# A change to a kernel

A Trainium2 kernel in Tile for eight cores. Each change is traced through the code before it is run; then its result is given, and at the end why.

## The inputs

From the reference program:

~~~python
kernel_name = 'mk_seq_postln_d1_jaxref_r8_3d908b'
~~~

The reference program's inputs, by name, type and shape, before any split over the cores:

~~~text
L0_attn_x: bfloat16 [4, 1024, 128]
L0_attn_ln_w: bfloat16 [128]
L0_attn_ln_b: bfloat16 [128]
L0_attn_W_in: bfloat16 [128, 512]
L0_attn_conv_w: bfloat16 [256, 1, 4]
L0_attn_conv_b: bfloat16 [256]
L0_attn_W_xproj: bfloat16 [256, 136]
L0_attn_W_dt: bfloat16 [8, 256]
L0_attn_b_dt: bfloat16 [256]
L0_attn_A_log: bfloat16 [256, 64]
L0_attn_D: bfloat16 [256]
L0_attn_W_out: bfloat16 [256, 128]
L0_ffn_router_w: bfloat16 [4, 128, 4]
L0_ffn_router_b: bfloat16 [4, 4]
L0_ffn_ln_g: bfloat16 [4, 4, 128]
L0_ffn_ln_b: bfloat16 [4, 4, 128]
L0_ffn_w1: bfloat16 [4, 4, 128, 512]
L0_ffn_b1: bfloat16 [4, 4, 512]
L0_ffn_w2: bfloat16 [4, 4, 512, 128]
L0_ffn_b2: bfloat16 [4, 4, 128]
~~~

## The kernel

This version passes the check below.

~~~python
from contextlib import ExitStack
import concourse.bass as bass
import concourse.tile as tile
from concourse import mybir
from concourse.replica_groups import get_cc_xor_peer_info
DT = mybir.dt
F32, BF = DT.float32, DT.bfloat16
ALU = mybir.AluOpType
AF = mybir.ActivationFunctionType
AX = mybir.AxisListType
PSUM = bass.MemoryType.PSUM
T = 1024
NW = 34
TP = 1056
EPS = 1e-5
P8 = ("core_a", "core_b")
L0 = "L0_attn_"
LF = "L0_ffn_"
def input_shard_spec():
    return {
        L0 + "x": (P8, None, None),
        L0 + "W_dt": (None, "hbm"),
        L0 + "b_dt": ("hbm",),
        L0 + "A_log": ("hbm", None),
        L0 + "D": ("hbm",),
        L0 + "W_out": ("hbm", None),
    }
def _bc(ap, dim, n):
    a = [list(d) for d in ap.ap]
    a.insert(dim, [0, n])
    return bass.AP(ap.tensor, ap.offset, a)
def _ap(ap, dims):
    return bass.AP(ap.tensor, ap.offset, [list(ap.ap[0])] + [list(d) for d in dims])
def kernel(tc, ins, outs):
    nc = tc.nc
    out = outs[0]
    i = {k[len(L0):] if k.startswith(L0) else k[len(LF):]: v for k, v in ins.items() if k.startswith(L0)}
    f = {k[len(LF):]: v for k, v in ins.items() if k.startswith(LF)}
    V, S, G, PE, SY = nc.vector, nc.scalar, nc.gpsimd, nc.tensor, nc.sync
    with ExitStack() as es:
        cst = es.enter_context(tc.tile_pool(name="cst", bufs=1))
        big = es.enter_context(tc.tile_pool(name="big", bufs=1))
        wk = es.enter_context(tc.tile_pool(name="wk", bufs=2))
        pid = nc.partition_id()
        h = pid % 2
        man = ExitStack()
        man.enter_context(tc.manual_schedule(engines={mybir.EngineType.PE, mybir.EngineType.Activation,
                                                      mybir.EngineType.DVE, mybir.EngineType.Pool}))
        x_sb = big.tile([128, 8, 128], BF, name="x_sb")
        xv = i["x"][0].rearrange("(t p) m -> p t m", p=128)
        wxi = big.tile([128, 2, 128], BF, name="wxi")
        wz = big.tile([128, 128], BF, name="wz")
        cw = big.tile([128, 2, 512], BF, name="cw")
        wx = big.tile([128, 2, 136], BF, name="wx")
        wdt = cst.tile([8, 128], BF, name="wdt")
        pp = cst.tile([128, 6], BF, name="pp")
        wout = big.tile([128, 128], BF, name="wout")
        alog = big.tile([128, 64], BF, name="alog")
        Win = i["W_in"]
        cwf = i["conv_w"].rearrange("d o k -> o (d k)")
        def col(eng, k, src):
            eng.dma_start(out=pp[:, k : k + 1], in_=src.rearrange("(d o) -> d o", o=1))
        offs = [h * 128, (1 - h) * 128]
        NL = "natural_log_exp_and_others"
        S.preload_act_table_set(NL)
        SY.dma_start(out=x_sb[:, 0:2], in_=xv[:, 0:2])
        SY.dma_start(out=cw[:, 0, :], in_=cwf[:, bass.ds(offs[0] * 4, 512)].broadcast_to([128, 512]))
        SY.dma_start(out=wxi[:, 0, :], in_=Win[:, bass.ds(offs[0], 128)])
        col(S, 0, i["ln_w"])
        col(S, 1, i["ln_b"])
        SY.dma_start(out=cw[:, 1, :], in_=cwf[:, bass.ds(offs[1] * 4, 512)].broadcast_to([128, 512]))
        SY.dma_start(out=wxi[:, 1, :], in_=Win[:, bass.ds(offs[1], 128)])
        col(SY, 4, i["conv_b"][bass.ds(offs[0], 128)])
        SY.dma_start(out=alog[:], in_=i["A_log"][:, :])
        col(SY, 5, i["conv_b"][bass.ds(offs[1], 128)])
        SY.dma_start(out=wx[:, 0, :], in_=i["W_xproj"][bass.ds(offs[0], 128), :])
        SY.dma_start(out=wx[:, 1, :], in_=i["W_xproj"][bass.ds(offs[1], 128), :])
        SY.dma_start(out=wdt[:], in_=i["W_dt"][:, :])
        col(SY, 2, i["b_dt"])
        SY.dma_start(out=x_sb[:, 2:8], in_=xv[:, 2:8])
        SY.dma_start(out=wz[:], in_=Win[:, bass.ds(h * 128 + 256, 128)])
        col(SY, 3, i["D"])
        SY.dma_start(out=wout[:], in_=i["W_out"][:, :])
        ones = cst.tile([128, 128], BF, name="ones")
        V.memset(ones[:], 1.0)
        ident = cst.tile([128, 128], BF, name="ident")
        G.affine_select(out=ident[:], in_=ones[:], pattern=[[-1, 128]], base=0, channel_multiplier=1,
                        compare_op=ALU.is_equal, fill=0.0)
        ec = cst.tile([128, 6], F32, name="ec")
        V.memset(ec[:], -0.5)
        epst = cst.tile([128, 1], F32, name="epst")
        V.memset(epst[:], EPS)
        u = big.tile([128, 2, TP], BF, name="u")
        sz = big.tile([128, T], BF, name="sz")
        dl = big.tile([128, TP], BF, name="dl")
        dtu = big.tile([128, TP], BF, name="dtu")
        Cb = big.tile([128, TP, 2], BF, name="Cb")
        yg1 = big.tile([128, TP], BF, name="yg1")
        xnT = big.tile([128, 3 + T], BF, name="xnT")
        V.memset(xnT[:, 0:3], 0.0)
        V.memset(u[:, :, T:], 0.0)
        V.memset(dl[:, T:], 0.0)
        V.memset(dtu[:, T:], 0.0)
        mj = cst.tile([128, 8], F32, name="mj")
        V.reduce_sum(mj[:], ident[:].rearrange("p (g a) -> p a g", a=8), axis=AX.X)
        mg = cst.tile([128, 8], F32, name="mg")
        V.reduce_sum(mg[:], ident[:].rearrange("p (d g a) -> p g d a", d=2, g=8), axis=AX.XY)
        mdh = cst.tile([128, 2], F32, name="mdh")
        V.reduce_sum(mdh[:], ident[:].rearrange("p (d a) -> p d a", d=2), axis=AX.X)
        i64 = cst.tile([128, 64], F32, name="i64")
        V.reduce_sum(i64[:], ident[:].rearrange("p (d r) -> p r d", d=2), axis=AX.X)
        ei = cst.tile([128, 64], F32, name="ei")
        V.memset(ei[:, 32:33], 0.0)
        V.tensor_copy(ei[:, 0:32], i64[:, 0:32])
        V.tensor_copy(ei[:, 33:64], i64[:, 32:63])
        mwq = cst.tile([128, 4], F32, name="mwq")
        V.reduce_sum(mwq[:], ei[:].rearrange("p (w t) -> p w t", t=16), axis=AX.X)
        mtf = cst.tile([128, 16], F32, name="mtf")
        V.reduce_sum(mtf[:], ei[:].rearrange("p (w t) -> p t w", t=16), axis=AX.X)
        mt = cst.tile([128, 16], BF, name="mt")
        V.tensor_copy(mt[:], mtf[:])
        ms1 = cst.tile([128, 1], F32, name="ms1")
        V.tensor_scalar(ms1[:], i64[:, 0:1], -1.0, 1.0, op0=ALU.mult, op1=ALU.add)
        mB0 = cst.tile([128, 4, 2], BF, name="mB0")
        mB1 = cst.tile([128, 4, 2], BF, name="mB1")
        xo = big.tile([128, 4, 128], BF, name="xo")
        snd = big.tile([128, 4, 128], BF, name="snd")
        rcv = big.tile([128, 4, 128], BF, name="rcv")
        res = big.tile([128, 4, 128], BF, name="res")
        every = big.tile([128, 8, 4, 128], BF, name="every")
        dA = [big.tile([128, 2, 64, 32], F32, name=f"dA{k}") for k in range(2)]
        for k in range(2):
            G.memset(dA[k][:, :, :, 0:1], 0.0)
        G.memset(every[:], 0.0)
        ps = es.enter_context(tc.tile_pool(name="ps", bufs=1, space=PSUM))
        st = big.tile([128, 8, 6], F32, name="st")
        mv = big.tile([128, 8, 2], F32, name="mv")
        rstd = big.tile([128, 8], F32, name="rstd")
        def ln_stats(t0, t1):
            for t in range(t0, t1):
                V.bn_stats(st[:, t, :], x_sb[:, t, :])
            for t in range(t0, t1):
                V.bn_aggr(mv[:, t, :], st[:, t, :])
        def ln_hat(t0, t1, E):
            xh = big.tile([128, t1 - t0, 128], BF, name=f"xh{t0}")
            for t in range(t0, t1):
                E.tensor_scalar(xh[:, t - t0, :], x_sb[:, t, :], mv[:, t, 0:1], rstd[:, t : t + 1], op0=ALU.subtract, op1=ALU.mult)
            return xh
        def ln_turn(t0, t1, xh, tag, act):
            pt = ps.tile([128, 128 * (t1 - t0)], BF, name="pt", tag=tag)
            for t in range(t1 - t0):
                PE.transpose(pt[:, t * 128 : t * 128 + 128], xh[:, t, :], ident[:])
            dst = xnT[:, 3 + t0 * 128 : 3 + t1 * 128]
            if act:
                S.activation(dst, pt[:], AF.Identity, bias=ppf[:, 1:2], scale=ppf[:, 0:1])
            else:
                V.tensor_scalar(dst, pt[:], ppf[:, 0:1], ppf[:, 1:2], op0=ALU.mult, op1=ALU.add)
        wck = big.tile([128, 2, 4, 128], BF, name="wck")
        def fold(eng, q):
            eng.tensor_tensor(wck[:, q], _bc(wxi[:, q, :], 1, 4), cw[:, q, :].rearrange("p (d k) -> p k d", k=4), ALU.mult)
        def conv(cs, q, tag):
            n = cs.stop - cs.start
            pc = ps.tile([128, n], F32, name="pc", tag=tag, bufs=2 if tag == "d" else 1)
            for k in range(4):
                PE.matmul(pc[:], wck[:, q, k, :], xnT[:, cs.start + k : cs.stop + k], start=k == 0, stop=k == 3)
            return S.activation(u[:, q, cs], pc[:], AF.Silu, bias=ppf[:, 4 + q : 5 + q])
        def gatez(cs, tag):
            pz = ps.tile([128, cs.stop - cs.start], F32, name="pz", tag=tag, bufs=2 if tag == "d" else 1)
            PE.matmul(pz[:], wz[:], xnT[:, 3 + cs.start : 3 + cs.stop], start=True, stop=True)
            S.activation(sz[:, cs], pz[:], AF.Silu)
        drs = {}
        def delta_low(cs, E):
            n = cs.stop - cs.start
            pr = ps.tile([8, n], F32, name="pr", tag="m")
            for q in range(2):
                PE.matmul(pr[:], wx[:, q, 0:8], u[:, q, cs], start=q == 0, stop=q == 1)
            dr = wk.tile([8, n], BF, name=f"dr{cs.start}", bufs=1)
            (V.tensor_copy if E is V else S.copy)(dr[:], pr[:])
            drs[cs.start] = dr
        def delta_soft(cs, E, tag):
            n = cs.stop - cs.start
            pd = ps.tile([128, n], F32, name="pd", tag=tag)
            PE.matmul(pd[:], wdt[:], drs[cs.start][:], start=True, stop=True)
            xx = wk.tile([128, n], F32, name="xx")
            ab = wk.tile([128, n], F32, name="ab")
            S.activation(ab[:], pd[:], AF.Abs, bias=ppf[:, 2:3])
            if E is not V:
                S.activation(xx[:], pd[:], AF.Relu, bias=ppf[:, 2:3])
            S.activation(ab[:], ab[:], AF.Exp, scale=-1.0)
            S.activation(ab[:], ab[:], AF.Ln, bias=1.0)
            if E is V:
                V.tensor_scalar(xx[:], pd[:], ppf[:, 2:3], 0.0, op0=ALU.add, op1=ALU.max)
            E.tensor_tensor(dl[:, cs], xx[:], ab[:], ALU.add)
            E.tensor_tensor(dtu[:, cs], dl[:, cs], u[:, 0, cs], ALU.mult)
        def cproj(cs, tag):
            pC = ps.tile([128, cs.stop - cs.start], F32, name="pC", tag=tag)
            for q in range(2):
                PE.matmul(pC[:], wcx[:, q, :], u[:, q, cs], start=q == 0, stop=q == 1)
            for d in range(2):
                S.copy(Cb[d * 64 : d * 64 + 64, cs, d], pC[d * 64 : d * 64 + 64, :])
        c0 = slice(0, 256)
        ln_stats(0, 2)
        S.activation(rstd[:, 0:2], mv[:, 0:2, 1], AF.Ln, bias=epst[:, 0:1])
        S.activation(rstd[:, 0:2], rstd[:, 0:2], AF.Exp, scale=-0.5)
        nA = big.tile([128, 64], F32, name="nA")
        S.activation(nA[:], alog[:], AF.Exp)
        S.preload_act_table(AF.Silu)
        fold(V, 0)
        ppf = cst.tile([128, 6], F32, name="ppf")
        V.tensor_copy(ppf[:, 0:2], pp[:, 0:2])
        xh0 = ln_hat(0, 2, V)
        ln_turn(0, 2, xh0, "u0", False)
        fold(V, 1)
        V.tensor_copy(ppf[:, 4:6], pp[:, 4:6])
        Aw = big.tile([128, 8, 128], BF, name="Aw")
        Ad = big.tile([128, 2, 64], BF, name="Ad")
        for d in range(2):
            G.tensor_scalar(Ad[:, d, :], nA[:], mdh[:, d : d + 1], -1.0, op0=ALU.mult, op1=ALU.mult)
        for g in range(8):
            G.tensor_scalar(Aw[:, g, :], Ad[:].rearrange("p d n -> p (d n)"), mg[:, g : g + 1], None, op0=ALU.mult)
        conv(c0, 0, "d")
        first_silu = conv(c0, 1, "d")
        S.preload_act_table_set(NL)
        mjb = cst.tile([128, 8, 62], BF, name="mjb")
        V.tensor_copy(mjb[:], _bc(mj[:], 2, 62))
        V.tensor_tensor(mB0[:], _bc(mwq[:], 2, 2), _bc(mdh[:], 1, 4), ALU.mult)
        V.tensor_copy(ppf[:, 2:3], pp[:, 2:3])
        V.tensor_scalar(mB1[:], mB0[:], ms1[:], None, op0=ALU.mult)
        delta_low(c0, V)
        ln_stats(2, 8)
        G.tensor_scalar(rstd[:, 2:8], mv[:, 2:8, 1], EPS, None, op0=ALU.add)
        G.tensor_tensor(rstd[:, 2:8], rstd[:, 2:8], ec[:], ALU.pow)
        delta_soft(c0, V, "u0")
        xh1 = ln_hat(2, 8, G)
        wcx = big.tile([128, 2, 128], BF, name="wcx")
        for q in range(2):
            G.tensor_copy(wcx[:, q].rearrange("p (d n) -> p d n", d=2), _bc(wx[:, q, 72:136], 1, 2))
        Dd = cst.tile([128, 2, 2, 64], BF, name="Dd")
        w1p = big.tile([128, 16, 512], BF, name="w1p")
        w2 = big.tile([128, 16, 4, 128], BF, name="w2")
        lgr = big.tile([32, 128], BF, name="lgr")
        b1r = big.tile([128, 512], BF, name="b1r")
        b2r = big.tile([128, 512], BF, name="b2r")
        rw = big.tile([128, 4, 4], BF, name="rw")
        rwf = big.tile([128, 4, 4], F32, name="rwf")
        rb = big.tile([1, 16], BF, name="rb")
        rbf = big.tile([1, 16], F32, name="rbf")
        onef = big.tile([1, 128], F32, name="onef")
        G.memset(onef[:], 1.0)
        lgf = big.tile([128, 2, 16], F32, name="lgf")
        tri = big.tile([128, 4, 4], F32, name="tri")
        identf = cst.tile([128, 128], F32, name="identf")
        id2 = cst.tile([128, 128], BF, name="id2")
        def bd_rows(cp):
            t0 = 62 * cp
            pb = ps.tile([128, 128], F32, name="pb", tag="m", bufs=1)
            for d in range(2):
                for q in range(2):
                    PE.matmul(pb[d * 64 : d * 64 + 64, 0:64], u[:, q, t0 : t0 + 64], wx[:, q, 8:72], start=q == 0, stop=q == 1)
            for d in range(2):
                PE.matmul(pb[d * 64 : d * 64 + 64, 64:128], dtu[:, t0 : t0 + 64], ident[:, d * 64 : d * 64 + 64], start=True, stop=True)
            bd = wk.tile([128, 128], BF, name="bd")
            S.copy(bd[:], pb[:])
            return bd
        def spread_delta(cp, E):
            t0 = 62 * cp
            dB = wk.tile([128, 8, 62], BF, name="dB")
            E.tensor_tensor(dB[:], _bc(dl[:, t0 + 1 : t0 + 63], 1, 8), mjb[:], ALU.mult)
            return dB
        def spread_bd(cp, bd, E1, E2):
            lB = wk.tile([128, 4, 2, 64], BF, name="lB", bufs=3)
            mB = mB0 if cp == 0 else mB1
            E1.tensor_tensor(lB[:].rearrange("p a b n -> p (a b) n"), _bc(bd[:, 0:64], 1, 8),
                             _bc(mB[:].rearrange("p a b -> p (a b)"), 2, 64), ALU.mult)
            rD = wk.tile([128, 64, 16], BF, name="rD", bufs=3)
            for a, b in ((0, 32), (32, 64)) if E2 is V else ((0, 64),):
                E2.tensor_tensor(rD[:, a:b], _bc(bd[:, 64 + a : 64 + b], 2, 16), _bc(mt[:], 1, b - a), ALU.mult)
            return lB, rD
        def decay(cp, g, dB):
            pa = ps.tile([128, 8, 64], F32, name="pa", tag="d", bufs=2)
            PE.matmul(pa[:, :, 0:62], Aw[:, g, :], dB[:], start=True, stop=True)
            return S.activation(dA[cp % 2][:, :, g * 8 : g * 8 + 8, 1:32].rearrange("p w j s -> p j w s"),
                         pa[:, :, 0:62].rearrange("p j (w s) -> p j w s", w=2), AF.Exp)
        NC = 17
        dBs, LR = {}, {}
        dBs[0] = spread_delta(0, V)
        bd0 = bd_rows(0)
        LR[0] = spread_bd(0, bd0, V, V)
        dBs[1] = spread_delta(1, V)
        for g in range(4):
            decay(0, g, dBs[0])
        bd1 = bd_rows(1)
        LR[1] = spread_bd(1, bd1, G, G)
        G.memset(rcv[:], 0.0)
        G.memset(Cb[0:64, :, 1:2], 0.0)
        G.memset(Cb[64:128, :, 0:1], 0.0)
        G.tensor_copy(ppf[:, 3:4], pp[:, 3:4])
        for d in range(2):
            for w in range(2):
                G.tensor_scalar(Dd[:, d, w, :], i64[:], ppf[:, 3:4], mdh[:, d : d + 1], op0=ALU.mult, op1=ALU.mult)
        late = []
        late.append(SY.dma_start(out=xo[:], in_=i["x"][0].rearrange("(t r p) m -> p t r m", p=128, r=2)[:, :, bass.ds(h, 1), :].rearrange("p t r m -> p t (r m)")))
        G.memset(b1r[:], 0.0)
        G.memset(b2r[:], 0.0)
        late.append(SY.dma_start(out=lgr[0:16], in_=f["ln_g"].rearrange("l e h -> (l e) h")))
        late.append(SY.dma_start(out=lgr[16:32], in_=f["ln_b"].rearrange("l e h -> (l e) h")))
        late.append(SY.dma_start(out=b1r[0:16], in_=f["b1"].rearrange("l e f -> (l e) f")))
        late.append(SY.dma_start(out=b2r[0:4], in_=f["b2"].rearrange("l e h -> l (e h)")))
        late.append(SY.dma_start(out=rw[:], in_=f["router_w"].rearrange("l h e -> h l e")))
        late.append(SY.dma_start(out=rb[:], in_=f["router_b"].rearrange("(o l) e -> o (l e)", o=1)))
        w1t = []
        for le in range(16):
            t = wk.tile([128, 512], BF, name="w1t", bufs=4)
            late.append(SY.dma_start(out=t[:], in_=f["w1"][le // 4, le % 4]))
            w1t.append(t)
            late.append(SY.dma_start(out=w2[:, le], in_=f["w2"][le // 4, le % 4].rearrange("(c f) h -> f c h", c=4)))
        for dm in late:
            tc.add_manual_dep(dm.ins, first_silu.ins.name, mybir.DependencyInfo(mybir.DependencyClass.Sync, mybir.DependencyReason.DATA), reason="late load")
        coll = es.enter_context(tc.collective(replica_groups=[list(range(8))], shared_outs=[rcv[:], every[:]], sems=8))
        def moe_consts():
            G.tensor_scalar(b1r[:], b1r[:], 1.0 / 128, None, op0=ALU.mult)
            G.tensor_copy(rwf[:], rw[:])
            G.tensor_copy(identf[:], ident[:])
            G.tensor_scalar(id2[:], ident[:], 2.0, None, op0=ALU.mult)
            G.memset(tri[:], 0.0)
            for e in range(1, 4):
                G.memset(tri[:, e, 0:e], 1e-30)
            G.tensor_copy(rbf[:], rb[:])
            pg = ps.tile([128, 32], BF, name="pg", tag="m")
            PE.transpose(pg[:], lgr[:], ident[0:32, 0:32])
            S.copy(lgf[:].rearrange("p a b -> p (a b)"), pg[:])
            G.tensor_tensor(lgf[:, 1], lgf[:, 1], lgf[:, 0], ALU.subtract)
            G.tensor_scalar(lgf[:, 1], lgf[:, 1], 1.0 / 128, None, op0=ALU.mult)
        lws = {}
        def moe_lw(le):
            lw = wk.tile([128, 128], BF, name="lw")
            G.tensor_scalar(lw[:], ident[:], lgf[:, 0, le : le + 1], lgf[:, 1, le : le + 1], op0=ALU.mult, op1=ALU.add)
            lws[le] = lw
        def moe_prep(le):
            pw = ps.tile([128, 512], F32, name="pw", tag="m")
            PE.matmul(pw[:], lws[le][:], w1t[le][:], start=True, stop=False)
            PE.matmul(pw[:], _ap(ident[:, le : le + 1], [(0, 128)]), b1r[:], start=False, stop=True)
            S.copy(w1p[:, le], pw[:])
        own = big.tile([128, 4, 128], F32, name="own")
        ygs = {}
        def gate(t, E):
            cs = slice(t * 256, t * 256 + 256)
            yg = wk.tile([128, 2, 128], BF, name="yg")
            E.tensor_tensor(yg[:].rearrange("p r m -> p (r m)"), yg1[:, cs], sz[:, cs], ALU.mult)
            ygs[t] = yg
        def send(t, E=None):
            yg = ygs[t]
            pq = ps.tile([128, 2, 128], F32, name="pq", tag="m")
            PE.matmul(pq[:, 0, :], yg[:, bass.ds(1 - h, 1), :].rearrange("p r m -> p (r m)"), wout[:], start=True, stop=True)
            PE.matmul(pq[:, 1, :], yg[:, bass.ds(h, 1), :].rearrange("p r m -> p (r m)"), wout[:], start=True, stop=False)
            PE.matmul(pq[:, 1, :], id2[:], xo[:, t, :], start=False, stop=True)
            cp = V.tensor_copy if E is V else S.copy
            cp(snd[:, t, :], pq[:, 0, :])
            cp(own[:, t, :], pq[:, 1, :])
            for arm in tc.SwitchCoreId([mybir.EngineType.Pool]):
                peer = get_cc_xor_peer_info(arm.logical, 1, node_id_4=arm.node_id_4)
                coll.remote_dma(rcv[:, t, :], snd[:, t, :], remote_sem=coll.sems[t], pid=peer.peer_pid,
                                routing_id=peer.peer_routing_id, dma_engine_mask=peer.peer_dma_mask)
                coll.wait_inc(coll.sems[t], bin(peer.peer_dma_mask).count("1"), acquire=[rcv[:, t, :]])
        x1 = big.tile([128, 4, 128], F32, name="x1")
        s6 = big.tile([128, 4, 6], F32, name="s6")
        m2 = big.tile([128, 4, 2], F32, name="m2")
        ra = big.tile([128, 4, 128], F32, name="ra")
        def norm1(t, E):
            E.tensor_tensor(ra[:, t, :], own[:, t, :], rcv[:, t, :], ALU.add)
        def norm2(t):
            V.bn_stats(s6[:, t, :], ra[:, t, :])
            V.bn_aggr(m2[:, t, :], s6[:, t, :])
        units = [(cp, w, jh) for cp in range(NC) for w in range(2 if cp < NC - 1 else 1) for jh in range(2)]
        hts, pus = {}, {}
        def drive(k):
            cp, w, jh = units[k]
            lB, rD = LR[cp]
            first = cp == 0 and w == 0
            pu = ps.tile([128, 32, 32], F32, name="pu", tag=f"u{jh}", bufs=1)
            for b in range(2):
                j0 = jh * 32 + b * 16
                for q in range(2):
                    PE.matmul(pu[:, b * 16 : b * 16 + 16, q * 16 : q * 16 + 16],
                              lB[:, w * 2 + q].rearrange("p d n -> p (d n)"), rD[:, j0 : j0 + 16, :],
                              start=q == 0, stop=q == 1 and first)
            if not first:
                for b in range(2):
                    j0 = jh * 32 + b * 16
                    src = hts[cp][:, 0, j0 : j0 + 16, 31] if w else hts[cp - 1][:, 1, j0 : j0 + 16, 31]
                    PE.matmul(pu[:, b * 16 : b * 16 + 16, 0], ident[:], src, start=False, stop=True)
            pus[k] = pu
        def scan(k):
            cp, w, jh = units[k]
            V.tensor_tensor_scan(hts[cp][:, w, jh * 32 : jh * 32 + 32, :].rearrange("p j s -> p (j s)"),
                                 dA[cp % 2][:, w, jh * 32 : jh * 32 + 32, :].rearrange("p j s -> p (j s)"),
                                 pus[k][:].rearrange("p j s -> p (j s)"), 0.0, ALU.mult, ALU.add)
        ENDS = (3, 4, 8, 12, 15, 16)
        pys = {"p": None, "p0": 0}
        def contract(cp, s0, s1, jh=None):
            nw = 2 if cp < NC - 1 else 1
            t0 = 62 * cp
            ht = hts[cp]
            if pys["p"] is None:
                pys["p"] = ps.tile([128, 4, 32, 2, 2], F32, name="py", tag="y", bufs=1)
                pys["p0"] = cp
                npair = min(e for e in ENDS if e >= cp) - cp + 1
                for w in range(nw):
                    for d in range(2):
                        PE.matmul(pys["p"][0 : 64 * nw, 0:npair, :, w, d], Dd[:, d, 0:nw, :].rearrange("p w j -> p (w j)"),
                                  _ap(u[:, 0, 62 * cp + 31 * w :], [(62, npair), (1, 32)]), start=w == 0 and d == 0, stop=False)
            py = pys["p"]
            j0, j1 = (0, 64 * nw) if jh is None else (jh * 32, jh * 32 + 32)
            for s in range(s0, s1):
                PE.matmul(py[j0:j1, cp - pys["p0"], s, 0:nw], _ap(ht[:, 0, j0, s:], [(32, j1 - j0)]),
                          _ap(Cb[:, t0 + s :, :], [(62, nw), (1, 2)]), start=False, stop=s == 31 and cp in ENDS)
        def evict(cp):
            nw = 2 if cp < NC - 1 else 1
            py, p0 = pys["p"], pys["p0"]
            npair = cp - p0 + 1
            tb = 62 * p0
            for w in range(nw):
                for d in range(2):
                    S.copy(_ap(yg1[d * 64 : d * 64 + 64, tb + 31 * w :], [(62, npair), (1, 32)]),
                           py[w * 64 : w * 64 + 64, 0:npair, :, w, d])
            pys["p"] = None
        c1, c2 = slice(256, 512), slice(512, 1024)
        def rest(step):
            if step == 0:
                ln_turn(2, 8, xh1, "y", True)
            elif step == 1:
                cproj(c0, "m")
                S.preload_act_table(AF.Silu)
            elif step == 2:
                for q in range(2):
                    conv(c1, q, "d")
            elif step == 3:
                for q in range(2):
                    conv(c2, q, "d")
            elif step == 5:
                delta_low(c1, G)
            elif step == 6:
                delta_soft(c1, G, "m")
            elif step == 10:
                cproj(c1, "m")
            elif step == 12:
                delta_low(c2, G)
            elif step == 14:
                delta_soft(c2, G, "m")
            elif step == 16:
                cproj(c2, "m")
        ms = es.enter_context(tc.tile_pool(name="ms", bufs=2))
        o = out.rearrange("b (t r p) m -> p t r b m", r=2, p=128)
        xs = [x1[:, t, :] for t in range(4)]
        st8, xT8, hh8, cm8 = {}, {}, {}, {}
        def rsqrt(m):
            r = ms.tile([128, 1], F32, name="r", bufs=8)
            G.tensor_scalar(r[:], m[:, 1:2], EPS, None, op0=ALU.add)
            G.tensor_tensor(r[:], r[:], ec[:, 0:1], ALU.pow)
            return r
        def stats(src):
            sb = ms.tile([128, 6], F32, name="sb", bufs=8)
            m = ms.tile([128, 2], F32, name="mm", bufs=8)
            V.bn_stats(sb[:], src)
            V.bn_aggr(m[:], sb[:])
            return m, rsqrt(m)
        def norm(dst, src, mr, E):
            E.tensor_scalar(dst, src, mr[0][:, 0:1], mr[1][:], op0=ALU.subtract, op1=ALU.mult)
        def norm3(t, E, n):
            m = m2[:, t, :]
            r = rsqrt(m)
            k = ms.tile([128, 1], F32, name="rk1", bufs=4)
            G.tensor_tensor(k[:], r[:], r[:], ALU.mult)
            G.tensor_tensor(k[:], k[:], m[:, 1:2], ALU.mult)
            G.tensor_scalar(k[:], k[:], EPS, None, op0=ALU.add)
            G.tensor_tensor(k[:], k[:], ec[:, 0:1], ALU.pow)
            G.tensor_tensor(k[:], k[:], r[:], ALU.mult)
            E.tensor_scalar(x1[:, t, :], ra[:, t, :], m[:, 0:1], r[:], op0=ALU.subtract, op1=ALU.mult)
            xh = ms.tile([128, 128], BF, name="xhm", bufs=4)
            E.tensor_scalar(xh[:], ra[:, t, :], m[:, 0:1], k[:], op0=ALU.subtract, op1=ALU.mult)
            hh8[n] = xh
            xin[n] = x1[:, t, :]
        TI = [0, 0, 0, 1, 0, 1, 1, 2, 1, 3, 2, 3, 2, 3, 2, 3]
        LI = [TI[:n].count(TI[n]) for n in range(16)]
        xin = {}
        def fA(n):
            xin[n] = xs[TI[n]]
            st8[n] = stats(xin[n])
        def fP(n, E=None):
            pf = ps.tile([128, 128], F32, name="pf", tag="m")
            PE.transpose(pf[:], xin[n], identf[:])
            xf = ms.tile([128, 128], F32, name="xf", bufs=3)
            (V.tensor_copy if E is V else S.copy)(xf[:], pf[:])
            cm8[n] = xf
        def fN(n, E=None):
            xh = ms.tile([128, 128], BF, name="xhm", bufs=4)
            norm(xh[:], xin[n], st8[n], E or V)
            hh8[n] = xh
        def fT(n, tag="y"):
            pt = ps.tile([128, 128], BF, name="ptm", tag=tag)
            PE.transpose(pt[:], hh8[n][:], ident[:])
            xT8[n] = pt
        def fX(n, act=False):
            xT = ms.tile([128, 128], BF, name="xT", bufs=3)
            if act:
                S.activation(xT[:], xT8[n][:], AF.Identity, bias=1.0)
            else:
                V.tensor_scalar(xT[:], xT8[n][:], 1.0, None, op0=ALU.add)
            xT8[n] = xT
        def fL(n):
            l = LI[n]
            pl = ps.tile([128, 4], F32, name="pl", tag="m")
            PE.matmul(pl[:], cm8[n][:], rwf[:, l, :], start=True, stop=False)
            PE.matmul(pl[:], onef[:], rbf[:, l * 4 : l * 4 + 4], start=False, stop=True)
            cm8[n] = pl
        def r_lo(n, E):
            lo = ms.tile([128, 4], F32, name="lo", bufs=4)
            if E is V:
                V.tensor_scalar(lo[:], cm8[n][:], 0.5, None, op0=ALU.mult)
            else:
                S.activation(lo[:], cm8[n][:], AF.Copy, scale=0.5)
            cm8[n] = {"lo": lo, "gt": ms.tile([128, 4, 4], F32, name="gt", bufs=3), "rk": ms.tile([128, 4], F32, name="rk", bufs=4),
                      "se": ms.tile([128, 4], F32, name="se", bufs=4), "mi": ms.tile([128, 4], F32, name="mi", bufs=4),
                      "th": ms.tile([128, 4], F32, name="th", bufs=4), "md": ms.tile([128, 1], F32, name="md", bufs=4)}
        def r_sub(n):
            c = cm8[n]
            V.tensor_tensor(c["gt"][:], _bc(c["lo"][:], 2, 4), _bc(c["lo"][:], 1, 4), ALU.subtract)
        def r_lt(n):
            c = cm8[n]
            V.tensor_tensor(c["gt"][:], c["gt"][:], tri[:], ALU.is_lt)
        def r_red(n):
            V.reduce_sum(cm8[n]["rk"][:], cm8[n]["gt"][:], axis=AX.X)
        def r_mid(n):
            c = cm8[n]
            V.scalar_tensor_tensor(c["mi"][:], c["rk"][:], 2.0, c["lo"][:], op0=ALU.is_lt, op1=ALU.mult, accum_out=c["md"][:])
        def r_sel(n):
            V.tensor_scalar(cm8[n]["se"][:], cm8[n]["rk"][:], 2.0, -0.5, op0=ALU.is_lt, op1=ALU.mult)
        def fR(n):
            c = cm8[n]
            lo, gt, rk, se, mi = (c[q] for q in ("lo", "gt", "rk", "se", "mi"))
            G.tensor_tensor(gt[:], _bc(lo[:], 2, 4), _bc(lo[:], 1, 4), ALU.subtract)
            G.tensor_tensor(gt[:], gt[:], tri[:], ALU.subtract)
            G.tensor_scalar(gt[:], gt[:], 0.0, None, op0=ALU.is_lt)
            G.tensor_tensor(gt[:, :, 0:2], gt[:, :, 0:2], gt[:, :, 2:4], ALU.add)
            G.tensor_tensor(rk[:], gt[:, :, 0], gt[:, :, 1], ALU.add)
            G.tensor_scalar(se[:], rk[:], 2.0, None, op0=ALU.is_lt)
            G.tensor_tensor(mi[:], se[:], lo[:], ALU.mult)
            G.tensor_tensor(mi[:, 0:2], mi[:, 0:2], mi[:, 2:4], ALU.add)
            G.tensor_tensor(c["md"][:], mi[:, 0:1], mi[:, 1:2], ALU.add)
            G.tensor_scalar(se[:], se[:], -0.5, None, op0=ALU.mult)
        def fH(n):
            c = cm8[n]
            S.activation(c["th"][:], c["lo"][:], AF.Tanh, bias=c["md"][:], scale=-2.0)
        def fC(n, onpool=False):
            c = cm8[n]
            cm = ms.tile([128, 4], F32, name="cm", bufs=4)
            if onpool:
                G.tensor_scalar(c["th"][:], c["th"][:], 1.0, None, op0=ALU.subtract)
                G.tensor_tensor(cm[:], c["th"][:], c["se"][:], ALU.mult)
            else:
                V.scalar_tensor_tensor(cm[:], c["th"][:], 1.0, c["se"][:], op0=ALU.subtract, op1=ALU.mult)
            cm8[n] = cm
        def up(n, part, early=False):
            l = LI[n]
            if part == 0:
                hh8[n] = ms.tile([128, 16, 128], BF, name="hh", bufs=3)
            c = 4 if early else 8
            for a in range(part * 8, part * 8 + 8, c):
                ph = ps.tile([128, c, 128], F32, name="ph", tag="d" if early else f"u{part}", bufs=2 if early else 1)
                for b in range(c):
                    fc = a + b
                    PE.matmul(ph[:, b, :], w1p[:, l * 4 + fc // 4, (fc % 4) * 128 : (fc % 4) * 128 + 128], xT8[n][:], start=True, stop=True)
                S.activation(hh8[n][:, a : a + c, :], ph[:], AF.Gelu)
        py8 = {}
        def down(n, half):
            l, hh = LI[n], hh8[n]
            py2 = ps.tile([128, 2, 128], F32, name="py2", tag="d", bufs=2)
            PE.matmul(py2[:].rearrange("p e m -> p (e m)"), _ap(ident[:, l : l + 1], [(0, 128)]), b2r[:, half * 256 : half * 256 + 256], start=True, stop=False)
            for b in range(2):
                e = half * 2 + b
                for c in range(4):
                    PE.matmul(py2[:, b, :], hh[:, e * 4 + c, :], w2[:, l * 4 + e, c, :], start=False, stop=b == 1 and c == 3)
            py8[n, half] = py2
        def comb(n, half):
            cm, x, py2 = cm8[n], xin[n], py8.pop((n, half))
            if half == 0:
                xn = ms.tile([128, 128], F32, name="xn", bufs=8)
                xs[TI[n]] = xn[:]
            xn = xs[TI[n]]
            for b in range(2):
                e = half * 2 + b
                V.scalar_tensor_tensor(xn, py2[:, b, :], cm[:, e : e + 1], x if e == 0 else xn, op0=ALU.mult, op1=ALU.add)
        yvs = {}
        def down_scan(n):
            cm = cm8[n]
            yv = ms.tile([128, 4, 128], BF, name="yv")
            for half in range(2):
                down(n, half)
                py2 = py8.pop((n, half))
                for b in range(2):
                    e = half * 2 + b
                    S.activation(yv[:, e, :], py2[:, b, :], AF.Identity, scale=cm[:, e : e + 1])
            yvs[n] = yv
        def sum_scan(n):
            yv = yvs[n]
            pv = ps.tile([128, 128], F32, name="pv", tag="m")
            for e in range(4):
                PE.matmul(pv[:], ident[:], yv[:, e, :], start=e == 0, stop=e == 3)
            xn = ms.tile([128, 128], F32, name="xn", bufs=8)
            S.copy(xn[:], pv[:])
            G.tensor_tensor(xn[:], xn[:], xin[n], ALU.add)
            xs[TI[n]] = xn[:]
        fins = {}
        def final_add(t, E):
            fin = ms.tile([128, 128], F32, name="fin", bufs=4)
            E.tensor_tensor(fin[:], xs[t], x1[:, t, :], ALU.add)
            fins[t] = fin
        def final_stats(t):
            fins[t] = (fins[t], stats(fins[t][:]))
        def final_send(t, E):
            fin, mr = fins[t]
            norm(res[:, t, :], fin[:], mr, E)
            for arm in tc.SwitchCoreId([mybir.EngineType.Pool]):
                rank = arm.logical % 8
                if rank:
                    peer = get_cc_xor_peer_info(arm.logical, rank, node_id_4=arm.node_id_4)
                    coll.remote_dma(every[:, rank, t, :], res[:, t, :], remote_sem=coll.sems[4 + t], pid=peer.peer_pid,
                                    routing_id=peer.peer_routing_id, dma_engine_mask=peer.peer_dma_mask)
                else:
                    inc = sum(bin(get_cc_xor_peer_info(arm.logical ^ k, k, node_id_4=arm.node_id_4).peer_dma_mask).count("1") for k in range(1, 8))
                    coll.wait_inc(coll.sems[4 + t], inc, acquire=[every[:, :, t, :]])
            SY.dma_start(out=o[:, t, 0, 0, :], in_=res[:, t, :])
            ev = every[:].rearrange("p (b r) t m -> p b r t m", r=2)
            SY.dma_start(out=o[:, t, 1, :, :], in_=ev[:, :, 1, t, :])
            SY.dma_start(out=o[:, t, 0, 1:, :], in_=ev[:, 1:, 0, t, :])
        tail = {}
        def at(k, fn):
            tail.setdefault(k, []).append(fn)
        first = {}
        def pre(k, fn):
            first.setdefault(k, []).append(fn)
        def scan_item(n, k0, b):
            if LI[n]:
                at(k0, lambda: fA(n))
                at(k0 + 1, lambda: fN(n, G))
                (pre if b else at)(k0 + 1 + b, lambda: fP(n))
                at(k0 + 2 + b, lambda: (fT(n, "m"), fX(n, True)))
            else:
                pre(k0 + 2 + b, lambda: fP(n))
                at(k0 + 2 + b, lambda: (fT(n, "m"), fX(n, True)))
            pre(k0 + 3 + b, lambda: (fL(n), r_lo(n, S)))
            at(k0 + 3 + b, lambda: fR(n))
            at(k0 + 5 + b, lambda: fC(n, True))
            at(k0 + 6 + b, lambda: down_scan(n))
            at(k0 + 7 + b, lambda: sum_scan(n))
        GELU = {34: [0], 42: [1], 50: [2], 51: [3], 58: [4], 59: [5]}
        for n, (k0, b) in enumerate(((30, 0), (38, 0), (46, 0), (46, 1), (54, 0), (54, 1))):
            scan_item(n, k0, b)
        at(62, lambda: final_add(0, G))
        at(63, lambda: final_stats(0))
        at(64, lambda: final_send(0, G))
        at(62, lambda: S.preload_act_table(AF.Gelu))
        at(62, lambda: fA(6))
        at(63, lambda: (fN(6, G), fP(6)))
        pre(64, lambda: fP(7))
        at(64, lambda: (fT(6, "m"), fX(6, True)))
        pre(65, lambda: (fL(6), r_lo(6, S), fT(7, "m"), fX(7, True)))
        at(65, lambda: (fR(6), fL(7), r_lo(7, S), fR(7)))
        hts[0] = wk.tile([128, 2, 64, 32], BF, name="ht", bufs=3)
        drive(0)
        for g in range(4, 8):
            decay(0, g, dBs[0])
        todo = {}
        preps = 0
        for k, (cp, w, jh) in enumerate(units):
            slot = k % 4
            if slot == 0 and cp + 1 < NC:
                hts[cp + 1] = wk.tile([128, 2, 64, 32], BF, name="ht", bufs=3)
            if k + 1 < len(units):
                drive(k + 1)
            scan(k)
            for fn in first.get(k, []):
                fn()
            gel = GELU.get(k, [])
            if cp == 0:
                if slot < 2:
                    for g in range(slot * 4, slot * 4 + 4):
                        decay(1, g, dBs[1])
                if slot == 1:
                    bd = bd_rows(2)
                    dBs[2] = spread_delta(2, G)
                    LR[2] = spread_bd(2, bd, G, G)
            else:
                if k == 4:
                    gatez(slice(0, 512), "d")
                    gatez(slice(512, 1024), "d")
                    S.preload_act_table_set(NL)
                for n in gel:
                    up(n, 0, True)
                if cp + 1 < NC:
                    busy = k - slot + 2 in GELU or cp + 1 == NC - 1
                    for g in ((slot * 4, slot * 4 + 1, slot * 4 + 2, slot * 4 + 3) if slot < 2 else ()) if busy else (slot * 2, slot * 2 + 1):
                        last_exp = decay(cp + 1, g, dBs[cp + 1])
                if cp < NC - 1:
                    contract(cp - 1, slot * 8, slot * 8 + 8)
                elif slot == 0:
                    contract(cp - 1, 0, 32)
                    evict(cp - 1)
                else:
                    contract(cp, 0, 32, 0)
                if slot == 1 and cp + 2 < NC:
                    bd = bd_rows(cp + 2)
                    dBs[cp + 2] = spread_delta(cp + 2, G)
                    LR[cp + 2] = spread_bd(cp + 2, bd, G, G)
                if slot == 0 and cp == 3:
                    moe_consts()
                    moe_lw(0)
                elif 4 <= cp and preps < 16:
                    moe_prep(preps)
                    preps += 1
                    if preps < 16:
                        moe_lw(preps)
                for n in gel:
                    up(n, 1, True)
                    if n < 6:
                        fH(n)
                        if k + 1 not in GELU:
                            S.preload_act_table_set(NL)
                if k + 1 in GELU and not gel:
                    S.preload_act_table(AF.Gelu)
            rest(k)
            for fn in todo.pop(k, []):
                fn()
            for fn in tail.get(k, []):
                fn()
            if 1 <= cp < NC - 1 and slot == 3 and cp - 1 in ENDS:
                evict(cp - 1)
                t = {4: 0, 8: 1, 12: 2}.get(cp - 1)
                if t is not None:
                    todo.setdefault(k + 1, []).append(lambda t=t: gate(t, G))
                    todo.setdefault(k + 2, []).append(lambda t=t: send(t))
                    todo.setdefault(k + 4, []).append(lambda t=t: norm1(t, G))
                    todo.setdefault(k + 6, []).append(lambda t=t: norm2(t))
                    todo.setdefault(k + 7, []).append(lambda t=t: norm3(t, G, TI.index(t)))
        contract(NC - 1, 0, 32, 1)
        evict(NC - 1)
        up(6, 0)
        gate(3, V)
        send(3, V)
        for n in range(6, 16):
            m = n + 1
            if n > 6:
                up(n, 0)
                r_lt(n) if n > 7 else None
            else:
                fH(n)
            up(n, 1)
            if 7 < m < 16:
                if LI[m]:
                    fA(m)
                fP(m)
            if n > 7:
                r_red(n)
                r_sel(n)
                r_mid(n)
            fH(n) if n > 6 else None
            down(n, 0)
            if 7 < m < 16:
                if LI[m]:
                    fN(m)
                fT(m)
                fX(m)
                fL(m)
            fC(n)
            comb(n, 0)
            if 7 < m < 16:
                r_lo(m, V)
            down(n, 1)
            comb(n, 1)
            if 7 < m < 16:
                r_sub(m)
            if LI[n] == 3:
                final_add(TI[n], V)
                final_stats(TI[n])
                final_send(TI[n], V)
            if n == 6:
                norm1(3, V)
                norm2(3)
            if n == 7:
                norm3(3, V, 9)
        man.close()
~~~

## The check

Each version is built for the chip and then run in the instruction-level simulator with its race detector on. The run must end, and the outputs must be finite and agree with the reference within bounds. A version can fail by a data race, a semaphore race, a deadlock, NaN or inf, wrong values, a read of memory that it has not written, or a refusal by the build. The simulator fills memory that was never written with NaN and refuses most reads of bytes that still belong to an earlier tile. Tile gives a tile its slot at its first write; tiles of one tag take their slots in the order in which the code first writes them, while other ready work may be reordered; a deadlock over slots is found when the kernel is built.

## Change 1, to the kernel above

~~~diff
--- before.py
+++ after.py
@@ -480,7 +480,7 @@
             E.tensor_scalar(xh[:], ra[:, t, :], m[:, 0:1], k[:], op0=ALU.subtract, op1=ALU.mult)
             hh8[n] = xh
             xin[n] = x1[:, t, :]
-        TI = [0, 0, 0, 1, 0, 1, 1, 2, 1, 3, 2, 3, 2, 3, 2, 3]
+        TI = [0, 1, 2, 0, 1, 3, 2, 0, 1, 3, 2, 0, 3, 1, 2, 3]
         LI = [TI[:n].count(TI[n]) for n in range(16)]
         xin = {}
         def fA(n):
@@ -590,26 +590,6 @@
             for b in range(2):
                 e = half * 2 + b
                 V.scalar_tensor_tensor(xn, py2[:, b, :], cm[:, e : e + 1], x if e == 0 else xn, op0=ALU.mult, op1=ALU.add)
-        yvs = {}
-        def down_scan(n):
-            cm = cm8[n]
-            yv = ms.tile([128, 4, 128], BF, name="yv")
-            for half in range(2):
-                down(n, half)
-                py2 = py8.pop((n, half))
-                for b in range(2):
-                    e = half * 2 + b
-                    S.activation(yv[:, e, :], py2[:, b, :], AF.Identity, scale=cm[:, e : e + 1])
-            yvs[n] = yv
-        def sum_scan(n):
-            yv = yvs[n]
-            pv = ps.tile([128, 128], F32, name="pv", tag="m")
-            for e in range(4):
-                PE.matmul(pv[:], ident[:], yv[:, e, :], start=e == 0, stop=e == 3)
-            xn = ms.tile([128, 128], F32, name="xn", bufs=8)
-            S.copy(xn[:], pv[:])
-            G.tensor_tensor(xn[:], xn[:], xin[n], ALU.add)
-            xs[TI[n]] = xn[:]
         fins = {}
         def final_add(t, E):
             fin = ms.tile([128, 128], F32, name="fin", bufs=4)
@@ -639,33 +619,16 @@
         first = {}
         def pre(k, fn):
             first.setdefault(k, []).append(fn)
-        def scan_item(n, k0, b):
-            if LI[n]:
-                at(k0, lambda: fA(n))
-                at(k0 + 1, lambda: fN(n, G))
-                (pre if b else at)(k0 + 1 + b, lambda: fP(n))
-                at(k0 + 2 + b, lambda: (fT(n, "m"), fX(n, True)))
-            else:
-                pre(k0 + 2 + b, lambda: fP(n))
-                at(k0 + 2 + b, lambda: (fT(n, "m"), fX(n, True)))
-            pre(k0 + 3 + b, lambda: (fL(n), r_lo(n, S)))
-            at(k0 + 3 + b, lambda: fR(n))
-            at(k0 + 5 + b, lambda: fC(n, True))
-            at(k0 + 6 + b, lambda: down_scan(n))
-            at(k0 + 7 + b, lambda: sum_scan(n))
-        GELU = {34: [0], 42: [1], 50: [2], 51: [3], 58: [4], 59: [5]}
-        for n, (k0, b) in enumerate(((30, 0), (38, 0), (46, 0), (46, 1), (54, 0), (54, 1))):
-            scan_item(n, k0, b)
-        at(62, lambda: final_add(0, G))
-        at(63, lambda: final_stats(0))
-        at(64, lambda: final_send(0, G))
-        at(62, lambda: S.preload_act_table(AF.Gelu))
-        at(62, lambda: fA(6))
-        at(63, lambda: (fN(6, G), fP(6)))
-        pre(64, lambda: fP(7))
-        at(64, lambda: (fT(6, "m"), fX(6, True)))
-        pre(65, lambda: (fL(6), r_lo(6, S), fT(7, "m"), fX(7, True)))
-        at(65, lambda: (fR(6), fL(7), r_lo(7, S), fR(7)))
+        GELU = {62: [0], 63: [1]}
+        for n, k0 in ((0, 48), (1, 52)):
+            pre(k0, lambda n=n: fP(n))
+            at(k0, lambda n=n: (fT(n, "m"), fX(n, True)))
+            pre(k0 + 1, lambda n=n: (fL(n), r_lo(n, S)))
+            at(k0 + 1, lambda n=n: fR(n))
+        at(63, lambda: fH(0))
+        at(64, lambda: (fH(1), fC(0, True), fC(1, True)))
+        pre(65, lambda: fP(2))
+        at(65, lambda: (fT(2, "m"), fX(2, True), down(0, 0), down(0, 1)))
         hts[0] = wk.tile([128, 2, 64, 32], BF, name="ht", bufs=3)
         drive(0)
         for g in range(4, 8):
@@ -698,7 +661,7 @@
                 for n in gel:
                     up(n, 0, True)
                 if cp + 1 < NC:
-                    busy = k - slot + 2 in GELU or cp + 1 == NC - 1
+                    busy = cp + 1 == NC - 1
                     for g in ((slot * 4, slot * 4 + 1, slot * 4 + 2, slot * 4 + 3) if slot < 2 else ()) if busy else (slot * 2, slot * 2 + 1):
                         last_exp = decay(cp + 1, g, dBs[cp + 1])
                 if cp < NC - 1:
@@ -715,17 +678,13 @@
                 if slot == 0 and cp == 3:
                     moe_consts()
                     moe_lw(0)
-                elif 4 <= cp and preps < 16:
+                elif slot % 2 == 0 and 4 <= cp and preps < 16:
                     moe_prep(preps)
                     preps += 1
                     if preps < 16:
                         moe_lw(preps)
                 for n in gel:
                     up(n, 1, True)
-                    if n < 6:
-                        fH(n)
-                        if k + 1 not in GELU:
-                            S.preload_act_table_set(NL)
                 if k + 1 in GELU and not gel:
                     S.preload_act_table(AF.Gelu)
             rest(k)
@@ -744,48 +703,67 @@
                     todo.setdefault(k + 7, []).append(lambda t=t: norm3(t, G, TI.index(t)))
         contract(NC - 1, 0, 32, 1)
         evict(NC - 1)
-        up(6, 0)
+        def nxt(n):
+            q = [m for m in range(n + 1, 16) if TI[m] == TI[n]]
+            return q[0] if q else None
+        comb(0, 0)
+        comb(0, 1)
+        fA(3)
+        fL(2)
+        r_lo(2, S)
+        down(1, 0)
         gate(3, V)
         send(3, V)
-        for n in range(6, 16):
+        down(1, 1)
+        for n in range(2, 17):
             m = n + 1
-            if n > 6:
-                up(n, 0)
-                r_lt(n) if n > 7 else None
-            else:
-                fH(n)
-            up(n, 1)
-            if 7 < m < 16:
-                if LI[m]:
-                    fA(m)
-                fP(m)
-            if n > 7:
-                r_red(n)
-                r_sel(n)
-                r_mid(n)
-            fH(n) if n > 6 else None
-            down(n, 0)
-            if 7 < m < 16:
-                if LI[m]:
-                    fN(m)
-                fT(m)
-                fX(m)
-                fL(m)
-            fC(n)
-            comb(n, 0)
-            if 7 < m < 16:
-                r_lo(m, V)
-            down(n, 1)
-            comb(n, 1)
-            if 7 < m < 16:
-                r_sub(m)
-            if LI[n] == 3:
-                final_add(TI[n], V)
-                final_stats(TI[n])
-                final_send(TI[n], V)
-            if n == 6:
+            if n == 3:
                 norm1(3, V)
                 norm2(3)
-            if n == 7:
-                norm3(3, V, 9)
+            if n == 4:
+                norm3(3, V, 5)
+            if m < 16 and m != 5:
+                fN(m)
+            if n < 16:
+                up(n, 0)
+            if m < 16:
+                fT(m)
+                fP(m)
+                fX(m)
+            if n < 16:
+                fH(n) if n > 2 else None
+                up(n, 1)
+                fC(n) if n > 2 else None
+            if n > 2:
+                down(n - 1, 0)
+            if m < 16:
+                fL(m)
+            comb(n - 1, 0)
+            if n > 2:
+                down(n - 1, 1)
+            if n == 2:
+                r_sub(2)
+                r_lt(2)
+                r_red(2)
+                r_sel(2)
+                r_mid(2)
+                fH(2)
+                fC(2)
+            if m < 16:
+                r_lo(m, V)
+            comb(n - 1, 1)
+            q = nxt(n - 1)
+            if m < 16:
+                r_sub(m)
+            if q:
+                fA(q)
+            if m < 16:
+                r_lt(m)
+                r_red(m)
+                r_sel(m)
+                r_mid(m)
+            if LI[n - 1] == 3:
+                final_add(TI[n - 1], V)
+                final_stats(TI[n - 1])
+                final_send(TI[n - 1], V)
         man.close()
~~~

### Trace

**Step 1, the hunks.**
- `TI` becomes `[0, 1, 2, 0, 1, 3, 2, 0, 1, 3, 2, 0, 3, 1, 2, 3]`. `LI`, `xs` and `TI.index(t)` follow from it.
- `down_scan` and `sum_scan` go, with tile `yv`, one "m" tile and one writer of tag `xn`.
- `scan_item` and its schedule go. Items 0 and 1 are routed at k=48/49 and 52/53, `GELU = {62: [0], 63: [1]}`, and item 2 is prepared at 65 beside `down(0, *)`.
- `busy` keeps only `cp + 1 == NC - 1`.
- `moe_prep` runs at even slots only.
- The in-loop `fH` and the reload of `NL` go.
- The tail loop becomes a pipeline over n=2..16 that touches tags d, m, y, u0, u1 and the `ms` tags, with `norm3(3, V, 5)` and the final sends.

**Step 2, the item tables.** Tile 0 appears at n=0,3,7,11; tile 1 at 1,4,8,13; tile 2 at 2,6,10,14; tile 3 at 5,9,12,15. Hence `LI` = 0,0,0,1,1,0,1,2,2,1,2,3,2,3,3,3. Each tile meets layers 0..3 in order. `TI.index` gives 0, 1, 2, and the literal 5 fits tile 3.

**Step 3, are items 0 to 2 ready when first used?** Evictions at k=23, 39 and 55 place `norm3` seven units later, at 30, 46 and 62. `fP(0)` is at 48, `fP(1)` at 52, `fP(2)` at 65. `xin` and `hh8` are therefore set, in Python and on the engines, before each read. The last k is 65, since there are 16·4+2 units, so `at(65)` does execute. The new lambdas bind `n=n`, and the others use literals.

**Step 4, are the weights finished?** `moe_prep` starts at k=16 and runs at 16, 18, 20, ..., 46, which is sixteen calls. `moe_lw(0)` came at k=12, and each later `moe_lw` precedes its prep. The first `up` is at 62, so every `w1p[:, le]` is written. The four `w1t` slots are freed as the preps run, so the later loads proceed well before `down(0, 0)` at 65 reads `w2`.

**Step 5, decays and activation tables.** For cp below 15, each slot emits decays `slot * 2, slot * 2 + 1`. At slot 3, g=6,7 of cp+1 are written into `dA[(cp + 1) % 2]`, whose previous reader, the scan of cp-1, is finished. `dB` has two slots: cp+1 in use, and cp+2 made at slot 1 after cp has ended. For cp=15 all eight groups come at k=60 and 61.

Does an Exp land after Gelu is loaded? At k=61 `S.preload_act_table(AF.Gelu)` follows the last decay. After it come Gelu, Tanh, Copy and Identity, with no Exp or Ln. The removed `NL` reloads served later decays, and none remain.

**Step 6, PSUM tag d at the seam.** At 62 and 63 each item takes four early `ph` tiles of [128,4,128] F32, 2 KiB or one bank, each drained by its Gelu. No decay runs there. At 65 `down(0,0)` and `down(0,1)` take both slots. `comb(0,0)` and `comb(0,1)` free them, and `down(1,0)` and `down(1,1)` are emitted after those. `comb(1, *)` runs in iteration 2, where `if n > 2` suppresses any new `down`. Iteration 3's `down(2,0)` follows them.

**Step 7, tag m, a single slot.** At 65: `fP(2)` pf, copied by ACT; `fT(2, "m")`, read by `fX(2, True)` on ACT. Next, `fL(2)` pl is read by `r_lo(2, S)`, then `send(3)` pq is read by V copies. In the loop: `fP(m)` pf, ACT copy, `fL(m)` pl, `r_lo(m, V)`, and the next `fP`. Every reader stands in the code before the next writer, so no slot is requested ahead of its release.

**Step 8, can the in-order queues close a cycle?** A middle trip, n=7, m=8:
- PE: up(7,0), fT(8), fP(8), up(7,1), down(6,0), fL(8), down(6,1).
- ACT: Gelu, xf copy, fH(7), Gelu.
- V: fN(8), fX(8), fC(7), comb(6,0), r_lo(8), comb(6,1), r_sub(8), fA(10), r_lt through r_mid.

`up(7)` needs `xT(7)` from trip 6; `fH(7)` needs `md(7)` from trip 6's `r_mid`; `down(6)` needs trip 6's Gelu. All wait backwards. On trip 2, `fH(2)` follows V's `r_mid(2)` and does not depend on the later `comb(1,1)`. On trip 16 only `down(15)`, `comb(15)` and the final work remain.

**Step 9, does each `fN(m)` have its statistics?** `fA(3)` precedes the loop. The `fA(q)` calls occur as 4 at n=2, 6 at 3, 7 at 4, 8 at 5, 9 at 6, 10 at 7, 11 at 8, 13 at 9, 12 at 10, 14 at 11, 15 at 13. `fN(m)` is at n=m-1: 4 at 3, 6 at 5, 12 at 11, 15 at 14. Each comes after its `fA`, and each `fA` follows the full `comb` of its predecessor. For m=5 `norm3` writes `hh8[5]` and `xin[5]` at n=4, before `fT(5)`. `norm1(3, V)` at n=3 follows `send(3)`.

**Step 10, SBUF rotation.** `hh` has 3 slots: hh(3) at n=3 takes hh(0)'s, whose `down(0)` is done. `xT` has 3: xT(3) follows up(0,1). `xhm` has 4: norm3's 0, 1, 2, then fN(3), then fN(4) on slot 0, transposed at 48. `gt` has 3: gt(3) in `r_sub(3)` follows `fR(0)`. `lo`, `th`, `se` and `cm` have 4, and item 4 comes long after item 0. `xn` has 8: the longest reuse gap is n to n+5 (8 to 13), and xn(8) needs xn(0), last read by comb(3,0). No rotation asks for a live slot.

**Step 11, operands and routing.** `fC(0, True)` runs on Pool with SBUF operands only; the Trainium skill (PSUM page) bars GpSimd from PSUM, and nothing new breaks that. `fR` has already scaled `se` by -0.5, and `r_sel` does so on V, so both `fC` forms agree. `r_sub(2)` through `fC(2)` finish before `comb(2,0)` at n=3.

**Step 12, the remote traffic.** `send(3)` and `final_send` run in the same order on all cores: tile 0 at n=12, tile 1 at 14, tile 2 at 15, tile 3 at 16, on semaphores 4..7, each used once. `fA(3)`'s Pool `rsqrt` precedes `send(3)`'s wait, and the peers' sends depend on nothing after that wait. No circular wait forms.

**Step 13, weighing.** Nothing found reaches a failure. The riskiest new access is `comb(0, *)` and `down(1, *)` on the two d banks across the loop boundary, closed by `if n > 2:` before `down(n - 1, 0)`. The remaining doubt is a slot cycle or wrong value missed in the reordered tail. The forecast is a pass.

Verdict before the run: it passes the check (chance of passing: 85 in 100).

### Result

The version passed the check.

## Why change 1 passed

A near version deadlocked:

~~~text
concourse.bass_interp.DeadlockException: Deadlock detected!
Tile pq_5722 (needed by I-5723, InstMatmult from kernel.py::354) is waiting for a slot of tag 'm' of pool 'ps' (bufs=1); all of that tag's slots are held by pl_5707.
If the tiles on a line above must be live at the same time, raise bufs= for their tag or give some of them another tag.
Core 0, ins I-5724, InstMatmult from kernel.py::355 deadlocked waiting for instruction I-5723, InstMatmult from kernel.py::354 to start in instruction I-5724
Core 0, ins I-5725, InstMatmult from kernel.py::356 deadlocked waiting for instruction I-5724, InstMatmult from kernel.py::355 to start in instruction I-5725
[cut]
~~~

From that version to this one:

~~~diff
--- before.py
+++ after.py
@@ -711,8 +711,8 @@
         fA(3)
         fL(2)
+        r_lo(2, S)
         down(1, 0)
         gate(3, V)
         send(3, V)
-        r_lo(2, V)
         down(1, 1)
         for n in range(2, 17):
~~~

The tightest place is the single slot of PSUM tag "m" between the unit loop and the pipelined loop. `fL(2)` writes `pl` there, and `send(3, V)` next writes `pq` under the same tag. Here `r_lo(2, S)` stands between them, so ScalarE reads `pl` before the code asks for `pq`, and the slot is released.

The near version had `r_lo(2, V)` after `send(3, V)`. Its message says `pq_5722`, needed by matmul I-5723, waits for a slot of tag 'm' with bufs=1, held by `pl_5707`. The two Matmults I-5724 and I-5725 wait behind it; likely these are the `pq` matmuls of `send(3, V)`. The circle follows from the code. `pq` needs `pl` released, which needs `r_lo(2, V)`. Under the manual schedule that stands on VectorE behind the two copies of `send`, and those copies need `pq`. The deciding rule, one slot whose holder must be read before the next tile's first write, comes from the message and the stated slot rule.

The lines differ in both place and engine. The early place alone breaks this circle; `r_lo(2, V)` placed there is not run. In the later trips, `r_lo(m, V)` likewise precedes the next `fP(m)`. Tile found the near deadlock while building, so nothing of it reaches a chip; this version's simulator pass settles nothing about one.

The trace in hindsight. Step 7 decided it: `pl` "read by `r_lo(2, S)`, then `send(3)` pq" is the order that the near version broke.

Step 5 is false at cp=0 in "For cp below 15, each slot emits decays `slot * 2, slot * 2 + 1`": there slots 0 and 1 emit four decays each and slots 2 and 3 none. The change leaves that branch alone, and nothing turns on it.

Step 12 is false in "precedes `send(3)`'s wait": `coll.wait_inc` executes nothing by default and holds no engine. The wait for `rcv[:, t, :]` falls on the later reader, `norm1(3, V)`.

Step 13 is false in "across the loop boundary, closed by `if n > 2:`": `comb(0, *)` and `down(1, *)` all stand before the loop, and `comb(0, 0)` and `comb(0, 1)` ahead of `down(1, 0)` close that hand-over. It ranked tag d highest, where the near run shows tag m.

The pass settles step 13's open doubt about a slot cycle or wrong value, for this check. No step rested on left-out lines.

To carry over. When a manually scheduled pipeline is reordered around a one-slot PSUM tag, check for each tile that its last reader stands before the next tile of the tag, and is not queued on its engine behind a reader of that next tile.
